# A change to a kernel

A Trainium2 kernel in raw Bass. Each change is traced through the code before it is run; then its result is given, and at the end why.

## The inputs

The reference program's inputs, by name, type and shape:

~~~text
L0_attn_x: float32 [4, 256, 256]
L0_attn_Wq: float32 [256, 256]
L0_attn_Wkv_down: float32 [64, 256]
L0_attn_Wk_up: float32 [256, 64]
L0_attn_Wv_up: float32 [256, 64]
L0_attn_Wo: float32 [256, 256]
L0_ffn_w_fc: float32 [1024, 256]
L0_ffn_w_proj: float32 [256, 1024]
~~~

## The kernel

This version passes the check below. Parts that the changes do not touch are left out, as marked.

~~~python
import concourse.bass as bass
from concourse import mybir
from contextlib import ExitStack
B, T, C, L, H, F = 4, 256, 256, 64, 16, 1024
HD = C // H
P = 128
WINDOW, SINK = 64, 4
TT_ = T // P
CC = C // P
FC = F // P
G = 4
NT = H // G
BLK = 64
LN_EPS, FFN_EPS = 1e-5, 1e-6
BIAS_ROWS = BLK + 2 * H + SINK
MASKED = -(2.0 ** 100)
NORM = 2.0 ** 8
KV_SCALE = 2.0 ** -6
LEAST = 2.0 ** -32
N_SUM = 1
UPPER, LOWER = slice(0, 2), slice(2, 5)
def layer_kernel(nc, x, wq, wkv, wku, wvu, wo, wfc, wproj, c_idf, c_idb, c_mask0, c_mask1,
# ... lines 23 to 25 left out
    ALU = mybir.AluOpType
    ACT = mybir.ActivationFunctionType
    AX = mybir.AxisListType
    ctx = ExitStack()
    with ctx:
        def sb(name, shape, dt):
            return ctx.enter_context(nc.sbuf_tensor(name, shape, dt))
        def sem(name):
            return ctx.enter_context(nc.semaphore(name))
        def flat(t):
            return t.rearrange("p a n -> p (a n)")
# ... lines 37 to 93 left out
        xn = sb("xn", [P, TT_, C], fp32)
        xh = sb("xh", [P, TT_, C], fp16)
        xl = sb("xl", [P, TT_, C], fp16)
        xhT = sb("xhT", [P, 3, TT_, CC, P], fp16)
        xlT = sb("xlT", [P, 3, TT_, CC, P], fp16)
        lat = sb("lat", [P, T], fp16)
        latS = sb("latS", [P, H, SINK], fp16)
        QH = sb("QH", [P, 2, 2, T], fp16)
        QL = sb("QL", [P, 2, 2, T], fp16)
        KH = sb("KH", [P, NT, T], fp16)
        KL = sb("KL", [P, NT, T], fp16)
        BDH = sb("BDH", [P, 2, H * SINK], fp16)
        BDL = sb("BDL", [P, 2, H * SINK], fp16)
        V = sb("V", [P, 2, 3, H // 2, 3, HD], fp32)
        pair_ones = sb("pair_ones", [P, 3, HD], fp32)
        vs = sb("vs", [2 * H * SINK, H // 2, HD], fp32)
        vsones = sb("vsones", [2 * H * SINK, H // 2, HD], fp32)
        mx = sb("mx", [P, TT_, H], fp32)
        smx = sb("smx", [P, TT_, H], fp32)
        mm = sb("mm", [P, TT_, H], fp32)
        mhl = sb("mhl", [P, TT_, 2, H], bf16)
        E = sb("E", [P, G, NT, T], fp32)
        ES = sb("ES", [2 * H * SINK, T], fp32)
        rden = sb("rden", [P, CC, T], fp32)
        y = sb("y", [P, CC, T], fp32)
        yhT = sb("yhT", [P, CC, T], fp16)
        ylT = sb("ylT", [P, CC, T], fp16)
        xres = sb("xres", [P, TT_, C], fp32)
        att = sb("att", [P, TT_, C], fp32)
        ffn = sb("ffn", [P, TT_, C], fp32)
        xff = sb("xff", [P, TT_, C], fp32)
        ob = sb("ob", [P, TT_, C], fp32)
        gl = sb("gl", [P, 2, TT_, F], fp32)
        sth = sb("sth", [P, TT_, 2, 6], fp32)
        mvh = sb("mvh", [P, TT_, 2], fp32)
        veh = sb("veh", [P, TT_], fp32)
        rsh = sb("rsh", [P, TT_], fp32)
        a2 = sb("a2", [P, TT_], fp32)
        gh = sb("gh", [P, TT_, F], fp16)
        glo = sb("glo", [P, TT_, F], fp16)
        ghT = sb("ghT", [P, TT_, FC, P], fp16)
        gloT = sb("gloT", [P, TT_, FC, P], fp16)
        ring = [ctx.enter_context(nc.psum_tensor(f"ring{i}", [P, 2, 512], fp32)) for i in range(3)]
        aux = ctx.enter_context(nc.psum_tensor("aux", [P, 512], fp32))
        acc = ctx.enter_context(nc.psum_tensor("acc", [P, 512], fp32))
        ps_wq, ps_wkv = ring[2][:, 1, :], aux[:, T:T + CC * L]
        ps_wo, ps_wku, ps_wvu = ring[1][:, 0, :], ring[1][:, 1, 0:C], ring[1][:, 1, C:2 * C]
        def stage(name, per):
            return sem(name), per
        ld_id = sem("ld_id"); ld_front = sem("ld_front"); ld_const = sem("ld_const"); ld_wf = sem("ld_wf"); ld_wp = sem("ld_wp")
        ld_w = [sem(f"ld_w{n}") for n in ("q", "kv", "ku", "vu", "o")]
        ld_x = stage("ld_x", 16); ld_res = stage("ld_res", 16); st_out = stage("st_out", 16)
        memsets = sem("memsets"); ones_ok = sem("ones_ok"); wsq_ok = sem("wsq_ok")
        N_SET = 9
        N_FRONT, N_CONST = 16 * 6, 16 * 3
        w_tr = sem("w_tr"); w_ev = sem("w_ev"); w_lo = sem("w_lo"); w_sq = sem("w_sq"); w_sqtot = sem("w_sqtot")
        bounds = sem("bounds"); rsqs = sem("rsqs"); roots = sem("roots"); scales = sem("scales"); undo = sem("undo")
        w_abs = [sem(f"w_abs{n}") for n in range(2)]; w_tot = sem("w_tot"); means = sem("means"); w_thr = sem("w_thr"); w_sign = [sem(f"w_sign{n}") for n in range(2)]; w_tern = sem("w_tern")
        dve_pro = sem("dve_pro")
        tr_x = sem("tr_x"); xh_0 = sem("xh_0"); xl_0 = sem("xl_0"); mm_lat = stage("mm_lat", 1); mm_q = stage("mm_q", 1)
        mm_k = stage("mm_k", 1); mm_v = stage("mm_v", 1)
        xh_ok = stage("xh_ok", 1); xl_ok = stage("xl_ok", 1); xT_ok = stage("xT_ok", 2 * 16)
        lath_ok = stage("lath_ok", 2); latl_ok = stage("latl_ok", 2); qh_ok = stage("qh_ok", 1); q_ok = stage("q_ok", 1)
        kh_ok = stage("kh_ok", 1); kl_ok = stage("kl_ok", 1); bdh_ok = stage("bdh_ok", 2); bdl_ok = stage("bdl_ok", 2)
        v_ok = stage("v_ok", 1); vs_ok = stage("vs_ok", 1)
        st1_ok = stage("st1_ok", TT_); var1 = stage("var1", TT_); ve1_ok = stage("ve1_ok", 1); rstd1 = stage("rstd1", 1); xn_ok = stage("xn_ok", TT_)
        row2 = stage("row2", 4); a1_ok = stage("a1_ok", 1)
        s1 = stage("s1", 4); red1 = stage("red1", 4); red1s = stage("red1s", 1)
        mm_ok = stage("mm_ok", 1); m_ok = stage("m_ok", 2); mT = stage("mT", 1); mT_ok = stage("mT_ok", 1)
        s2 = stage("s2", 4); s2s = stage("s2s", 1); ex = stage("ex", 4); exs = stage("exs", 1)
        pv = stage("pv", CC); rden_ok = stage("rden_ok", CC); y_ok = stage("y_ok", CC)
        yh_ok = stage("yh_ok", CC); yl_ok = stage("yl_ok", CC); mm_wo = stage("mm_wo", 1)
        fc = stage("fc", TT_); gelu = stage("gelu", TT_); gT_ok = [stage(f"gT_ok{i}", 32) for i in range(TT_)]; gh_ok = stage("gh_ok", TT_); glo_ok = stage("glo_ok", TT_)
        sth_ok = stage("sth_ok", 2 * TT_); varh = stage("varh", TT_); row_h = stage("row_h", 2); a2_ok = stage("a2_ok", 1)
        pr = stage("pr", TT_); ffn_ok = stage("ffn_ok", TT_)
        fcT_ok = sem("fcT_ok"); prT_ok = sem("prT_ok"); sparks = sem("sparks"); last_xa = sem("last_xa"); mm_last = sem("mm_last"); last_ok = sem("last_ok"); last_out = sem("last_out")
        att_ok = stage("att_ok", 1); xa_ok = stage("xa_ok", 1); o_ok = stage("o_ok", 1)
        def wait(eng, st, b, k=None):
            s, per = st
            v = b * per + (per if k is None else k)
            if v > 0:
                eng.wait_ge(s, v)
        def lat_bank(f):
            return slot("lat", f)[:, 0, 0:T] if f > 1 else aux[:, 0:T]
        x_v = x.rearrange("b (i p) c -> b p i c", p=P)
        out_v = out.rearrange("b (i p) c -> b p i c", p=P)
        def projection_slots(f):
            return [("f_q", f, 0, [(q_ok, f, 1)]), ("f_k", f, 0, [(kl_ok, f, 1)]),
                    ("f_v", f, 0, [(v_ok, f, 1), (vs_ok, f, 1), (red1s, f, 1)])]
        def maxima_slot(f, r):
            return [("f_p1", f, r, [(red1, f, r + 1)])]
        def score_slots(b, rounds):
            return [("p2", b, r, [(ex, b, r + 1)]) for r in rounds]
        def fc_slot(a, i):
            return [("fc", a, i, [(gelu, a, i + 1)])]
        ORDER = [("f_tr", 0, 0, [])] + projection_slots(0)
# ... lines 190 to 206 left out
        AT = {(name, b, i): n for n, (name, b, i, _) in enumerate(ORDER)}
        def slot(name, b, i=0):
            return ring[(AT[(name, b, i)] + 2) % 3]
        block = ctx.enter_context(nc.Block())
        @block.sync
        def _(sp):
            sp.dma_start(xin[:], x_v[0]).then_inc(ld_x[0], 16)
            sp.dma_start(idf[:], c_idf).then_inc(ld_id, 16)
            for w, dst, n in ((wku, wku_r, 2), (wvu, wvu_r, 3)):
                for d in range(2):
                    sp.dma_start(dst[:, :, d, :], w.rearrange("(c p) k -> p c k", p=P)).then_inc(ld_w[n], 16)
            sp.dma_start(wfc_r[:], wfc.rearrange("(c p) k -> p c k", p=P)).then_inc(ld_wf, 16)
            for dst, src in ((gmask, c_gmask), (vsmask, c_vsmask), (idb, c_idb), (mask0, c_mask0),
                             (mask1, c_mask1), (msink, c_msink)):
                view = dst[:].bitcast(mybir.dt.uint16) if dst.dtype == bf16 else dst[:]
                sp.dma_start(view, src).then_inc(ld_front, 16)
            sp.dma_start(wpr_r[:], wproj.rearrange("(c p) k -> p c k", p=P)).then_inc(ld_wp, 16)
            for dst, src in ((mov, c_mov), (bias, c_bias), (vsones, c_vsones)):
                view = dst[:].bitcast(mybir.dt.uint16) if dst.dtype == bf16 else dst[:]
                sp.dma_start(view, src).then_inc(ld_const, 16)
            def rows_turned(n):
                wait(sp, mm_q, n - 3)
                wait(sp, fc, n - 3)
                for ok, src, dst in ((xh_ok, xh, xhT), (xl_ok, xl, xlT)):
                    wait(sp, ok, n - 1)
                    sp.dma_start_transpose(dst[:, n % 3].rearrange("p i c n -> p (i c) n"), flat(src)).then_inc(xT_ok[0], 16)
            def hidden_high_turned(b, i):
                wait(sp, pr, b - 1, i + 1)
                wait(sp, gh_ok, b, i + 1)
                sp.dma_start_transpose(ghT[:, i], gh[:, i, :]).then_inc(gT_ok[i][0], 16)
            def hidden_low_turned(b, i):
                wait(sp, glo_ok, b, i + 1)
                sp.dma_start_transpose(gloT[:, i], glo[:, i, :]).then_inc(gT_ok[i][0], 16)
            def first_turned():
                sp.wait_ge(w_tern, 1)
                sp.dma_start_transpose(fcT[:].rearrange("p k c n -> p (k c) n"), tern[:, 0]).then_inc(fcT_ok, 16)
            def second_turned():
                sp.wait_ge(w_tern, 1 + CC)
                sp.dma_start_transpose(prT[:].rearrange("p c k n -> p (c k) n"), tern[:, 1]).then_inc(prT_ok, 16)
            for b in range(B):
                if b:
                    hidden_high_turned(b - 1, 0)
                    hidden_high_turned(b - 1, 1)
                    hidden_low_turned(b - 1, 0)
                    hidden_low_turned(b - 1, 1)
                else:
                    rows_turned(1)
                    first_turned()
                    second_turned()
                if b + 2 < B:
                    rows_turned(b + 2)
                if b == B - 1:
                    for i in range(TT_):
                        hidden_high_turned(b, i)
                        hidden_low_turned(b, i)
                wait(sp, xa_ok, b - 1)
                sp.dma_start(xres[:], x_v[b]).then_inc(ld_res[0], 16)
                if b:
                    wait(sp, o_ok, b - 1)
                    sp.dma_start(out_v[b - 1], ob[:]).then_inc(st_out[0], 16)
            for i in range(TT_):
                sp.wait_ge(last_ok, i + 1)
                sp.dma_start(out_v[B - 1][:, i, :], ob[:, i, :]).then_inc(last_out, 16)
            wait(sp, st_out, B - 2)
            sp.wait_ge(last_out, 16 * TT_)
        @block.gpsimd
        def _(pool):
# ... lines 274 to 280 left out
            pool.wait_ge(memsets, N_SET)
            def norms(k, part):
                pool.wait_ge(bounds, k + 1)
                nc.gpsimd.tensor_tensor(rsq[:, part], sq[:, part], neghalf[:, part], ALU.pow).then_inc(rsqs, 1)
                pool.wait_ge(rsqs, k + 1)
                nc.gpsimd.tensor_tensor(root[:, part], sq[:, part], rsq[:, part], ALU.mult).then_inc(roots, 1)
            def row_factor(n):
                wait(pool, var1, n)
                nc.gpsimd.tensor_scalar(ve1[:], mv1[:, :, 1], LN_EPS, None, ALU.add).then_inc(ve1_ok[0], 1)
                wait(pool, ve1_ok, n)
                nc.gpsimd.tensor_tensor(rs1[:], ve1[:], neghalf[:, 0:TT_], ALU.pow).then_inc(rstd1[0], 1)
            def second_row_factor(n):
                wait(pool, rstd1, n)
                nc.gpsimd.tensor_tensor(vr[:], mv1[:, :, 1], rs1[:], ALU.mult).then_inc(row2[0], 1)
                wait(pool, row2, n, 1)
                nc.gpsimd.tensor_tensor(vn[:], vr[:], rs1[:], ALU.mult).then_inc(row2[0], 1)
                wait(pool, row2, n, 2)
                nc.gpsimd.tensor_scalar(ve2[:], vn[:], FFN_EPS, None, ALU.add).then_inc(row2[0], 1)
                wait(pool, row2, n, 3)
                wait(pool, a1_ok, n - 2)
                nc.gpsimd.tensor_tensor(rs2[:, n % 2, :], ve2[:], neghalf[:, 0:TT_], ALU.pow).then_inc(row2[0], 1)
            def first_scale(f):
                wait(pool, row2, f)
                wait(pool, gelu, f - 2)
                pool.wait_ge(means, 1)
                nc.gpsimd.tensor_scalar(a1[:, f % 2, :], rs2[:, f % 2, :], gam[:, 0:1], None, ALU.mult).then_inc(a1_ok[0], 1)
            def second_scale(b):
                wait(pool, varh, b)
                nc.gpsimd.tensor_scalar(veh[:], mvh[:, :, 1], FFN_EPS, None, ALU.add).then_inc(row_h[0], 1)
                wait(pool, row_h, b, 1)
                nc.gpsimd.tensor_tensor(rsh[:], veh[:], neghalf[:, 0:TT_], ALU.pow).then_inc(row_h[0], 1)
                wait(pool, row_h, b, 2)
                wait(pool, ffn_ok, b - 1)
                if b == 0:
                    pool.wait_ge(means, 4)
                nc.gpsimd.tensor_scalar(a2[:], rsh[:], gam2[:, 0:1], None, ALU.mult).then_inc(a2_ok[0], 1)
            def residual(b):
                wait(pool, ffn_ok, b)
                wait(pool, ld_res, b)
                nc.gpsimd.tensor_tensor(xff[:], ffn[:], xres[:], ALU.add).then_inc(xa_ok[0], 1)
            def result(b):
                wait(pool, xa_ok, b)
                wait(pool, att_ok, b)
                wait(pool, st_out, b - 1)
                nc.gpsimd.tensor_tensor(ob[:], att[:], xff[:], ALU.add).then_inc(o_ok[0], 1)
            row_factor(0)
            norms(0, UPPER)
            second_row_factor(0)
            norms(1, LOWER)
            row_factor(1)
            second_row_factor(1)
            for b in range(B):
                if b + 1 < B:
                    first_scale(b)
                if b + 2 < B:
                    row_factor(b + 2)
                    second_row_factor(b + 2)
                if b:
                    second_scale(b - 1)
                if b == B - 2:
                    first_scale(B - 1)
                if b:
                    residual(b - 1)
                    result(b - 1)
            second_scale(B - 1)
        @block.scalar
        def _(act):
            act.dma_start(wq_r[:], wq.rearrange("(c p) k -> p c k", p=P)).then_inc(ld_w[0], 16)
            act.dma_start(wkv_r[:], wkv).then_inc(ld_w[1], 16)
            act.dma_start(wo_r[:], wo.rearrange("(c p) k -> p c k", p=P)).then_inc(ld_w[4], 16)
            for n, w in enumerate((wq_r, wkv_r, wku_r, wvu_r, wo_r)):
                act.wait_ge(ld_w[n], 32 if n in (2, 3) else 16)
                if n == 0:
                    act.wait_ge(wsq_ok, 1)
                once = w[:, :, 0, :] if len(w.shape) == 4 else w[:] if len(w.shape) == 3 else w[:].unsqueeze(1)
                rows, a, k = once.shape
                nc.scalar.activation(junk[0:rows, n, 0:a * k].rearrange("p (a k) -> p a k", a=a), once, ACT.Square, accum_out=wsq[0:rows, n, 0:1]).then_inc(w_sq, 1)
            def next_rows(n):
                wait(act, xn_ok, n - 1)
                act.dma_start(xin[:], x_v[n]).then_inc(ld_x[0], 16)
            def down_weights():
                act.wait_ge(scales, 1)
                act.wait_ge(w_tr, 1)
                nc.scalar.activation(wkvT[:, 0], ps_wkv.rearrange("p (c l) -> p c l", c=CC).unsqueeze(2).to_broadcast([P, CC, 2, L]), ACT.Copy, scale=sc[:, 1:2]).then_inc(w_ev, 1)
            def query_weights():
                nc.scalar.activation(flat(wqT[:, 0]), ps_wq, ACT.Copy, scale=sc[:, 0:1]).then_inc(w_ev, 1)
            def up_weights():
                act.wait_ge(scales, 2)
                act.wait_ge(w_tr, 2)
                act.wait_ge(memsets, N_SET)
                for e in range(2):
                    nc.scalar.activation(wkT[:, 0, e, :, e, :], ps_wku.rearrange("p (m e d) -> p m e d", e=2, d=HD)[:, :, e, :],
                                         ACT.Copy, scale=sc[:, 2:3]).then_inc(w_ev, 1)
                nc.scalar.activation(wvT[:, 0], ps_wvu, ACT.Copy, scale=sc[:, 3:4]).then_inc(w_ev, 1)
            def output_weights():
                act.wait_ge(w_tr, 3)
                nc.scalar.activation(woT[:, 0], ps_wo.rearrange("p (c k) -> p c k", c=CC), ACT.Copy, scale=sc[:, 4:5]).then_inc(w_ev, 1)
            def weight_signs(n):
                act.wait_ge((ld_wf, ld_wp)[n], 16)
                nc.scalar.activation(signs[:, n], flat((wfc_r, wpr_r)[n]), ACT.Sign).then_inc(w_sign[n], 1)
# ... lines 381 to 387 left out
            def hidden(b, i):
                wait(act, fc, b, i + 1)
                if i == 0:
                    wait(act, a1_ok, b)
                    wait(act, glo_ok, b - 2)
                    wait(act, varh, b - 2)
                nc.scalar.activation(gl[:, b % 2, i, :], flat(slot("fc", b, i)), ACT.Gelu, scale=a1[:, b % 2, i:i + 1]).then_inc(gelu[0], 1)
            def first_rows_high():
                act.wait_ge(tr_x, 1)
                nc.scalar.activation(xhT[:, 0], slot("f_tr", 0)[:, 0, :].rearrange("p (i c n) -> p i c n", i=TT_, c=CC), ACT.Copy).then_inc(xh_0, 1)
            def rows_high(n):
                wait(act, xn_ok, n)
                wait(act, xT_ok, n - 2)
                nc.scalar.activation(xh[:], xn[:], ACT.Copy).then_inc(xh_ok[0], 1)
            def hidden_high(b, i):
                wait(act, gelu, b, i + 1)
                if b == 0:
                    act.wait_ge(means, 2)
                wait(act, gT_ok[i], b - 1)
                nc.scalar.activation(gh[:, i, :], gl[:, b % 2, i, :], ACT.Copy, scale=gam_r[:, 0:1]).then_inc(gh_ok[0], 1)
            def sink_exponentials(b):
                wait(act, s2s, b)
                wait(act, pv, b - 1)
                nc.scalar.activation(ES[:], aux[:, 0:T], ACT.Exp, scale=un[:, 0:1]).then_inc(exs[0], 1)
# ... lines 412 to 418 left out
            def latents_high(f):
                wait(act, mm_lat, f)
                wait(act, mm_v, f - 1)
                nc.scalar.activation(lat[:], lat_bank(f), ACT.Copy).then_inc(lath_ok[0], 1)
                nc.scalar.activation(latS[:], lat_bank(f)[:, 0:SINK].unsqueeze(1).to_broadcast([P, H, SINK]),
                                     ACT.Copy).then_inc(lath_ok[0], 1)
            def queries_high(f):
                wait(act, mm_q, f)
                wait(act, q_ok, f - 2)
                nc.scalar.activation(flat(QH[:, f % 2]), slot("f_q", f)[:, 0, :], ACT.Copy).then_inc(qh_ok[0], 1)
            def keys_high(f):
                wait(act, mm_k, f)
                wait(act, s2, f - 1)
                nc.scalar.activation(flat(KH), flat(slot("f_k", f)), ACT.Copy, scale=KV_SCALE).then_inc(kh_ok[0], 1)
            def values_moved(f):
                wait(act, mm_v, f)
                wait(act, pv, f - 2)
                nc.scalar.activation(V[:, f % 2].rearrange("p j m s d -> p (j m) s d")[:, :, 0:3:2, :], flat(slot("f_v", f))[:, 0:3 * C]
                                     .rearrange("p (m s d) -> p m s d", s=2, d=HD), ACT.Copy, scale=KV_SCALE).then_inc(v_ok[0], 1)
            def attended_high(b, c):
                wait(act, y_ok, b, c + 1)
                if c == 0:
                    wait(act, mm_wo, b - 1)
                nc.scalar.activation(yhT[:, c, :], y[:, c, :], ACT.Copy).then_inc(yh_ok[0], 1)
# ... lines 443 to 449 left out
            def attended(b):
                wait(act, mm_wo, b)
                wait(act, o_ok, b - 1)
                nc.scalar.activation(att[:], acc[:].rearrange("p (i c) -> p i c", i=TT_), ACT.Copy, scale=un[:, 1:2]).then_inc(att_ok[0], 1)
            def table_ahead(b, function):
                done = 2 * b + (function == ACT.Exp)
                if done:
                    act.wait_ge(sparks, done)
                nc.scalar.activation(spark[:, 1:2], spark[:, 0:1], function).then_inc(sparks, 1)
# ... lines 459 to 503 left out
                    keys_high(f)
                    values_moved(f)
                    table_ahead(b, ACT.Gelu)
                    attended_high(b, 0)
                    hidden(b, 0)
                    attended_high(b, 1)
                    hidden_high(b, 0)
                    hidden(b, 1)
                    hidden_high(b, 1)
                    if f == B - 1:
                        hidden(f, 0)
                        hidden(f, 1)
                    table_ahead(b, ACT.Exp)
                else:
                    attended_high(b, 0)
                    attended_high(b, 1)
        @block.vector
        def _(dve):
            pro = [0]
            def did_pro(ins):
                pro[0] += 1
                ins.then_inc(dve_pro, 1)
            def settle_pro():
                dve.wait_ge(dve_pro, pro[0])
            def squared_norms(k, part):
                dve.wait_ge(w_sqtot, k + 1)
                nc.vector.tensor_scalar(sq[:, part], acc[:, 0:10].rearrange("p (a c) -> p a c", a=5)[:, part, 0], LEAST, None, ALU.max).then_inc(bounds, 1)
            def scale_factors(k, part):
                dve.wait_ge(rsqs, k + 1)
                nc.vector.tensor_scalar(sc[:, part], rsq[:, part], NORM, None, ALU.mult).then_inc(scales, 1)
            def undo_factors():
                dve.wait_ge(roots, 2)
                did_pro(nc.vector.tensor_scalar(rr[:, 0:1], root[:, 0:1], root[:, 2:3], 1.0 / (NORM ** 2 * HD ** 0.5), ALU.mult, ALU.mult))
                did_pro(nc.vector.tensor_scalar(rr[:, 1:2], root[:, 4:5], root[:, 3:4], NORM ** -2, ALU.mult, ALU.mult))
                settle_pro()
                nc.vector.tensor_scalar(un[:], rr[:], root[:, 1:2], 1.0 / (NORM * KV_SCALE), ALU.mult, ALU.mult).then_inc(undo, 1)
            def low(ev, k, lo, src, hi):
                dve.wait_ge(w_ev, ev)
                nc.vector.scalar_tensor_tensor(out=lo, in0=src, scalar=sc[0:src.shape[0], k:k + 1], in1=hi,
                                               op0=ALU.mult, op1=ALU.subtract).then_inc(w_lo, 1)
            def down_weights_low():
                dve.wait_ge(scales, 1)
                for d in range(2):
                    low(1, 1, wkvT[:, 1, :, d, :], ps_wkv.rearrange("p (c l) -> p c l", c=CC), wkvT[:, 0, :, d, :])
            def query_weights_low():
                low(2, 0, flat(wqT[:, 1]), ps_wq, flat(wqT[:, 0]))
            def other_weights_low():
                dve.wait_ge(scales, 2)
                dve.wait_ge(memsets, N_SET)
                for e in range(2):
                    low(4, 2, wkT[0:L, 1, e, :, e, :], ps_wku[0:L].rearrange("p (m e d) -> p m e d", e=2, d=HD)[:, :, e, :], wkT[0:L, 0, e, :, e, :])
                low(5, 3, wvT[0:L, 1], ps_wvu[0:L], wvT[0:L, 0])
                low(6, 4, woT[:, 1], ps_wo.rearrange("p (c k) -> p c k", c=CC), woT[:, 0])
            def weight_means(n):
                at = slice(n, n + 1)
                dve.wait_ge(w_tot, n + 1)
                did_pro(nc.vector.tensor_reduce(out=gsum[:, at], in_=acc[:, n * N_SUM:(n + 1) * N_SUM], axis=AX.X, op=ALU.add))
                settle_pro()
                nc.vector.tensor_scalar(gam[:, at], gsum[:, at], 1.0 / (F * C), None, ALU.mult).then_inc(means, 1)
                did_pro(nc.vector.tensor_scalar(thr[:, at], gsum[:, at], 1.0 / (F * C), FFN_EPS, ALU.mult, ALU.add))
                if n == 0:
                    did_pro(nc.vector.tensor_scalar(gam_c[:], gsum[:, 0:1], 1.0 / (F * C), LEAST ** 3, ALU.mult, ALU.max))
                settle_pro()
                nc.vector.tensor_scalar(pthr[:, at], thr[:, at], 0.5, None, ALU.mult).then_inc(w_thr, 1)
                dve.wait_ge(means, 2 * n + 1)
                if n == 0:
                    nc.vector.reciprocal(gam_r[:], gam_c[:]).then_inc(means, 1)
                else:
                    nc.vector.tensor_scalar(gam2[:], gam[:, 0:1], gam[:, 1:2], None, ALU.mult).then_inc(means, 1)
            def first_ternary():
                dve.wait_ge(w_abs[0], N_SUM)
                dve.wait_ge(w_thr, 1)
                nc.vector.scalar_tensor_tensor(out=tern[:, 0], in0=flat(wfc_r), scalar=pthr[:, 0:1], in1=signs[:, 0],
                                               op0=ALU.is_gt, op1=ALU.mult).then_inc(w_tern, 1)
            def second_ternary():
                dve.wait_ge(w_abs[1], N_SUM)
                dve.wait_ge(w_thr, 2)
                for c in range(CC):
                    did_pro(nc.vector.scalar_tensor_tensor(out=tern2[:, c * F:(c + 1) * F], in0=wpr_r[:, c, :], scalar=pthr[:, 1:2],
                                                           in1=signs[:, 1, c * F:(c + 1) * F], op0=ALU.is_gt, op1=ALU.mult,
                                                           accum_out=tsum[:, c:c + 1]))
                settle_pro()
                did_pro(nc.vector.tensor_scalar(tmean[:], tsum[:], 1.0 / F, None, ALU.mult))
                settle_pro()
                for c in range(CC):
                    nc.vector.tensor_scalar(tern[:, 1, c * F:(c + 1) * F], tern2[:, c * F:(c + 1) * F], tmean[:, c:c + 1], None,
                                            ALU.subtract).then_inc(w_tern, 1)
            def row_stats(n):
                wait(dve, ld_x, n)
                for i in range(TT_):
                    nc.vector.bn_stats(st1[:, i, :], xin[:, i, :]).then_inc(st1_ok[0], 1)
                wait(dve, st1_ok, n)
                wait(dve, row2, n - 1)
                for i in range(TT_):
                    nc.vector.bn_aggr(mv1[:, i, :], st1[:, i, :]).then_inc(var1[0], 1)
            def row_norm(n):
                wait(dve, rstd1, n)
                wait(dve, var1, n)
                if n:
                    dve.wait_ge(tr_x, 1)
                wait(dve, xh_ok, n - 2)
                wait(dve, xl_ok, n - 2)
                for i in range(TT_):
                    nc.vector.tensor_scalar(xn[:, i, :], xin[:, i, :], mv1[:, i, 0:1], rs1[:, i:i + 1],
                                            ALU.subtract, ALU.mult).then_inc(xn_ok[0], 1)
            def first_rows_low():
                dve.wait_ge(xh_0, 1)
                nc.vector.tensor_tensor(xlT[:, 0], slot("f_tr", 0)[:, 0, :].rearrange("p (i c n) -> p i c n", i=TT_, c=CC), xhT[:, 0], ALU.subtract).then_inc(xl_0, 1)
            def rows_low(n):
                wait(dve, xn_ok, n)
                wait(dve, xh_ok, n - 1)
                wait(dve, xT_ok, n - 2)
                nc.vector.tensor_tensor(xl[:], xn[:], xh[:], ALU.subtract).then_inc(xl_ok[0], 1)
            def latents_low(f):
                wait(dve, lath_ok, f)
                nc.vector.tensor_tensor(lat[L:P], lat_bank(f)[L:P], lat[L:P], ALU.subtract).then_inc(latl_ok[0], 1)
                nc.vector.tensor_tensor(latS[L:P], lat_bank(f)[L:P, 0:SINK].unsqueeze(1).to_broadcast([L, H, SINK]), latS[L:P], ALU.subtract).then_inc(latl_ok[0], 1)
            def queries(f):
                wait(dve, qh_ok, f)
                nc.vector.tensor_tensor(flat(QL[:, f % 2]), slot("f_q", f)[:, 0, :], flat(QH[:, f % 2]), ALU.subtract).then_inc(q_ok[0], 1)
            def keys_low(f):
                wait(dve, kh_ok, f)
                nc.vector.scalar_tensor_tensor(out=flat(KL), in0=flat(slot("f_k", f)), scalar=KV_SCALE,
                                               in1=flat(KH), op0=ALU.mult, op1=ALU.subtract).then_inc(kl_ok[0], 1)
# ... lines 628 to 636 left out
            def sink_values(f):
                wait(dve, v_ok, f)
                wait(dve, pv, f - 1, 1)
                nc.vector.scalar_tensor_tensor(out=vs[:], in0=slot("f_v", f)[:, 1, C:C + P].rearrange("p (h d) -> p h d", d=HD), scalar=KV_SCALE,
                                               in1=vsmask[:].unsqueeze(2).to_broadcast([P, H // 2, HD]), op0=ALU.mult, op1=ALU.mult).then_inc(vs_ok[0], 1)
            def sink_row_maxima(f):
                wait(dve, v_ok, f)
                nc.vector.tensor_reduce(out=flat(smx), in_=slot("f_v", f)[:, 1, 512 - TT_ * H * SINK:512].rearrange("p (h s) -> p h s", s=SINK),
                                        axis=AX.X, op=ALU.max).then_inc(red1s[0], 1)
            def maxima(f, r):
                wait(dve, s1, f, r + 1)
                i, gp = divmod(r, 2)
                nc.vector.tensor_reduce(out=mx[:, i, 8 * gp:8 * gp + 8], in_=slot("f_p1", f, r)[:].rearrange("p a (t k) -> p (a t) k", t=NT),
                                        axis=AX.X, op=ALU.max).then_inc(red1[0], 1)
# ... lines 651 to 660 left out
            def maxima_moved(b):
                wait(dve, mT, b)
                wait(dve, s2, b - 1)
                nc.vector.tensor_copy(mov[BLK:BLK + 2 * H, :], aux[BLK:BLK + 2 * H, 0:T // 2].bitcast(bf16)).then_inc(mT_ok[0], 1)
            def hidden_stats(b, i):
                wait(dve, gelu, b, i + 1)
                for j in range(2):
                    nc.vector.bn_stats(sth[:, i, j, :], gl[:, b % 2, i, 512 * j:512 * j + 512]).then_inc(sth_ok[0], 1)
                wait(dve, sth_ok, b, 2 * i + 2)
                if i == 0:
                    wait(dve, a2_ok, b - 1)
                nc.vector.bn_aggr(mvh[:, i, :], flat(sth[:, i])).then_inc(varh[0], 1)
            def hidden_low(b, i):
                wait(dve, gh_ok, b, i + 1)
                wait(dve, gT_ok[i], b - 1)
                nc.vector.scalar_tensor_tensor(out=glo[:, i, :], in0=gl[:, b % 2, i, :], scalar=gam_r[:, 0:1],
                                               in1=gh[:, i, :], op0=ALU.mult, op1=ALU.subtract).then_inc(glo_ok[0], 1)
            def normalised(b, c):
                wait(dve, pv, b, c + 1)
                o = (acc, aux)[c]
                nc.vector.reciprocal(rden[:, c, :], o[:, T:2 * T]).then_inc(rden_ok[0], 1)
                wait(dve, rden_ok, b, c + 1)
                if c == 0:
                    wait(dve, yl_ok, b - 1)
                    wait(dve, yh_ok, b - 1)
                nc.vector.tensor_tensor(y[:, c, :], o[:, 0:T], rden[:, c, :], ALU.mult).then_inc(y_ok[0], 1)
            def attended_low(b, c):
                wait(dve, yh_ok, b, c + 1)
                if c == 0:
                    wait(dve, mm_wo, b - 1)
                nc.vector.tensor_tensor(ylT[:, c, :], y[:, c, :], yhT[:, c, :], ALU.subtract).then_inc(yl_ok[0], 1)
            def last_sum(b, i):
                wait(dve, pr, b, i + 1)
                wait(dve, a2_ok, b)
                wait(dve, ld_res, b)
                wait(dve, o_ok, b - 1)
                nc.vector.scalar_tensor_tensor(out=xff[:, i, :], in0=slot("F2", b)[:, i, 0:C], scalar=a2[:, i:i + 1],
                                               in1=xres[:, i, :], op0=ALU.mult, op1=ALU.add).then_inc(last_xa, 1)
            def last_result(b, i):
                dve.wait_ge(mm_last, i + 1)
                wait(dve, st_out, b - 1)
                dve.wait_ge(last_xa, TT_)
                nc.vector.scalar_tensor_tensor(out=ob[:, i, :], in0=(aux, acc)[i][:, 0:C], scalar=un[:, 1:2],
                                               in1=xff[:, i, :], op0=ALU.mult, op1=ALU.add).then_inc(last_ok, 1)
            row_stats(0)
            squared_norms(0, UPPER)
            row_norm(0)
            scale_factors(0, UPPER)
            down_weights_low()
            squared_norms(1, LOWER)
            first_rows_low()
            scale_factors(1, LOWER)
            query_weights_low()
            latents_low(0)
            other_weights_low()
            row_stats(1)
            dve.wait_ge(ld_front, N_FRONT)
            queries(0)
            sink_keys(0, False)
            keys_low(0)
            maxima(0, 0)
            sink_values(0)
            sink_row_maxima(0)
            maxima(0, 1)
            maxima(0, 2)
            maxima(0, 3)
            row_maxima(0)
            sink_keys(0, True)
            undo_factors()
            dve.wait_ge(ld_const, N_CONST)
            for b in range(B):
                f, a = b + 1, b - 1
                maxima_moved(b)
                if b:
                    hidden_low(a, 0)
                    if f < B:
                        latents_low(f)
                    hidden_low(a, 1)
                    if b + 2 < B:
                        row_stats(b + 2)
                    hidden_stats(a, 0)
                    if b + 2 < B:
                        row_norm(b + 2)
                    hidden_stats(a, 1)
                    if b + 2 < B:
                        rows_low(b + 2)
                else:
                    row_norm(1)
                    weight_means(0)
                    rows_low(1)
                    first_ternary()
                    weight_means(1)
                    row_stats(2)
                    latents_low(1)
                    row_norm(2)
                    second_ternary()
                    rows_low(2)
                if f < B:
                    queries(f)
                    sink_keys(f, False)
                    keys_low(f)
                    sink_keys(f, True)
                    normalised(b, 0)
                    sink_values(f)
                    sink_row_maxima(f)
                    maxima(f, 0)
                    maxima(f, 1)
                    normalised(b, 1)
                    attended_low(b, 0)
                    attended_low(b, 1)
                    maxima(f, 2)
                    maxima(f, 3)
                    row_maxima(f)
                else:
                    hidden_stats(b, 0)
                    hidden_stats(b, 1)
                    hidden_low(b, 0)
                    hidden_low(b, 1)
                    normalised(b, 0)
                    normalised(b, 1)
                    attended_low(b, 0)
                    attended_low(b, 1)
                    for i in range(TT_):
                        last_sum(b, i)
                    for i in range(TT_):
                        last_result(b, i)
        @block.tensor
        def _(pe):
            N_LO = 7
            HALVES = ((0, 0), (0, 1), (1, 0))
            taken = [0]
            def take(name, b, i=0):
                n = taken[0]
                taken[0] += 1
                assert ORDER[n][:3] == (name, b, i), (ORDER[n][:3], name, b, i)
                if n >= 3:
                    for st, at, k in ORDER[n - 3][3]:
                        wait(pe, st, at, k)
                    if n == 3:
                        pe.wait_ge(xl_0, 1)
                return ring[(n + 2) % 3]
            def kept_busy(n, bank):
                pe.wait_ge(ones_ok, 1)
                for _ in range(n):
                    nc.tensor.matmul(bank[:, 0:P], ones[:], ones[:], start=True, stop=True)
            def weights_in():
                pe.wait_ge(ld_id, 16)
                pe.wait_ge(ld_w[0], 16)
                for c in range(CC):
                    for h in range(CC):
                        nc.tensor.transpose(ps_wq[:, c * C + h * P:c * C + (h + 1) * P], wq_r[:, h, c * P:(c + 1) * P], idf[:])
                pe.wait_ge(ld_w[1], 16)
                for c in range(CC):
                    last = nc.tensor.transpose(ps_wkv[:, c * L:(c + 1) * L], wkv_r[:, c * P:(c + 1) * P], idf[0:L, 0:L])
                last.then_inc(w_tr, 1)
                weight_norms(0, UPPER)
                for n, (w, dst) in enumerate(((wku_r, ps_wku), (wvu_r, ps_wvu))):
                    pe.wait_ge(ld_w[2 + n], 32)
                    for h in range(CC):
                        last = nc.tensor.transpose(dst[:, h * P:(h + 1) * P], w[:, h].rearrange("p d l -> p (d l)"), idf[:])
                last.then_inc(w_tr, 1)
                pe.wait_ge(ld_w[4], 16)
                for c in range(CC):
                    for h in range(CC):
                        last = nc.tensor.transpose(ps_wo[:, c * C + h * P:c * C + (h + 1) * P], wo_r[:, h, c * P:(c + 1) * P], idf[:])
                last.then_inc(w_tr, 1)
            def weight_norms(k, part):
                pe.wait_ge(w_sq, part.stop)
                if k:
                    pe.wait_ge(bounds, k)
                nc.tensor.matmul(acc[:, 2 * part.start:2 * part.stop], ones[:], flat(wsq[:, part]), start=True, stop=True).then_inc(w_sqtot, 1)
            def weight_totals(n):
                pe.wait_ge(w_abs[n], N_SUM)
                pe.wait_ge(bounds, 2)
                if n:
                    pe.wait_ge(w_thr, n)
                nc.tensor.matmul(acc[:, n * N_SUM:(n + 1) * N_SUM], ones[:], wsum[:, n, :], start=True, stop=True).then_inc(w_tot, 1)
            def transposed_rows():
                s = take("f_tr", 0)
                for i in range(TT_):
                    wait(pe, xn_ok, 0, i + 1)
                    for c in range(CC):
                        last = nc.tensor.transpose(s[:, 0, i * C + c * P:i * C + (c + 1) * P], xn[:, i, c * P:(c + 1) * P], idf[:])
                last.then_inc(tr_x, 1)
            def latents(f):
                if f == 0:
                    pe.wait_ge(xh_0, 1)
                    pe.wait_ge(xl_0, 1)
                    pe.wait_ge(w_lo, 2)
                wait(pe, xT_ok, f - 1)
                if f == 1:
                    wait(pe, exs, 0)
                o = take("lat", f)[:, 0, 0:T] if f > 1 else aux[:, 0:T]
                for n, (x_half, w_half) in enumerate(HALVES):
                    for c in range(CC):
                        last = nc.tensor.matmul(o.rearrange("p (i n) -> p i n", i=TT_), wkvT[:, w_half, c].rearrange("p d l -> p (d l)"), (xhT, xlT)[x_half][:, f % 3, :, c, :],
                                                start=(n == 0 and c == 0), stop=(n == 2 and c == CC - 1))
                last.then_inc(mm_lat[0], 1)
            def q_products(f):
                if f == 0:
                    pe.wait_ge(w_ev, 2)
                s = take("f_q", f)
                for u in range(2):
                    for n, (x_half, w_half) in enumerate(((0, 0), (1, 0), (0, 1))):
                        if f == 0 and u == 0 and w_half:
                            pe.wait_ge(w_lo, 3)
                        for c in range(CC):
                            last = nc.tensor.matmul(s[:, 0, u * T:(u + 1) * T].rearrange("p (i n) -> p i n", i=TT_),
                                                    wqT[:, w_half, c, u * P:(u + 1) * P], (xhT, xlT)[x_half][:, f % 3, :, c, :],
                                                    start=(n == 0 and c == 0), stop=(n == 2 and c == CC - 1), skip_group_check=True)
                last.then_inc(mm_q[0], 1)
            def k_products(f):
                wait(pe, lath_ok, f)
                wait(pe, latl_ok, f)
                if f == 0:
                    pe.wait_ge(w_lo, N_LO)
                    pe.wait_ge(memsets, N_SET)
                s = take("f_k", f)
                for t in range(NT):
                    for w_half in range(2):
                        last = nc.tensor.matmul(s[:, t // 2, (t % 2) * T:(t % 2 + 1) * T],
                                                wkT[:, w_half, t % 2, t // 2 * G:t // 2 * G + G].rearrange("p g e d -> p (g e d)"), lat[:],
                                                start=(w_half == 0), stop=(w_half == 1), skip_group_check=True)
                last.then_inc(mm_k[0], 1)
            def v_products(f):
                s = take("f_v", f)
                for j in range(3):
                    for w_half in range(2):
                        last = nc.tensor.matmul(s[:, j // 2, (j % 2) * C:(j % 2 + 1) * C], lat[:, BLK * j:BLK * j + P],
                                                wvT[:, w_half], start=(w_half == 0), stop=(w_half == 1), skip_group_check=True)
                for w_half in range(2):
                    for d in range(2):
                        nc.tensor.matmul(s[BLK * d:BLK * d + BLK, 1, C:C + P], latS[:].rearrange("p h s -> p (h s)"), wvT[:, w_half, d * P:(d + 1) * P],
                                         start=(w_half == 0), stop=(w_half == 1), skip_group_check=True)
                sink_maxima(f, s[:, 1, 512 - TT_ * H * SINK:512]).then_inc(mm_v[0], 1)
            def sink_maxima(f, o):
                if f == 0:
                    pe.wait_ge(ld_front, N_FRONT)
                wait(pe, qh_ok, f)
                wait(pe, bdh_ok, f)
                nc.tensor.matmul(o[:, 0:H * SINK], idb[:], msink[:], start=True, stop=False, skip_group_check=True)
                for i in range(TT_):
                    for u in range(2):
                        last = nc.tensor.matmul(o[:, i * H * SINK:(i + 1) * H * SINK], QH[:, f % 2, u, i * P:(i + 1) * P], BDH[:, u, :],
                                                start=False, stop=(u == 1), skip_group_check=True)
                return last
            def window_maxima(f, r):
                if r == 0:
                    wait(pe, qh_ok, f)
                    wait(pe, kh_ok, f)
                s = take("f_p1", f, r)
                i, gp = divmod(r, 2)
                for a in range(2):
                    nc.tensor.matmul(s[:, a, :].rearrange("p (t k) -> p t k", t=NT), idb[:],
                                     (mask0, mask1)[i][:].unsqueeze(1).to_broadcast([P, NT, P]), start=True, stop=False, skip_group_check=True)
                for t in range(NT):
                    for q0, n, k0 in (((0, P, 0),), ((P, BLK, BLK), (P + BLK, BLK, P)))[i]:
                        for a in range(2):
                            g = 32 * (2 * gp + a)
                            last = nc.tensor.matmul(s[q0 % P:q0 % P + n, a, P * t:P * t + P], QH[g:g + 32, f % 2, t // 2, q0:q0 + n], KH[g:g + 32, t, k0:k0 + P],
                                                    start=False, stop=True, skip_group_check=True)
                last.then_inc(s1[0], 1)
# ... lines 923 to 1017 left out
                if c == 0:
                    wait(pe, vs_ok, b)
                    wait(pe, v_ok, b)
                    wait(pe, exs, b)
                    wait(pe, att_ok, b - 1)
                    wait(pe, ffn_ok, min(b - 1, B - 3))
                    if b + 1 < B:
                        wait(pe, latl_ok, b + 1)
                    for part, w in enumerate((vs, vsones)):
                        for d, o in enumerate((acc, aux)):
                            nc.tensor.matmul(o[:, part * T:(part + 1) * T], w[d * n:(d + 1) * n].rearrange("p h d -> p (h d)"), ES[d * n:(d + 1) * n],
                                             start=(part == 0), stop=False, skip_group_check=True)
                for s in range(2):
                    for q0, m, j in ((0, P, 0), (P, BLK, 1), (P + BLK, BLK, 2)):
                        for part in range(2):
                            for k in range(4):
                                t, g = 2 * c + s, k
                                w = pair_ones[:, s:s + 2, :] if part else V[:, b % 2, j, 4 * c + k, s:s + 2, :]
                                last = nc.tensor.matmul((acc, aux)[c][32 * k:32 * k + 32, part * T + q0:part * T + q0 + m], w.rearrange("p a d -> p (a d)"),
                                                        E[:, g, t, q0:q0 + m], start=False, stop=True, skip_group_check=True)
                last.then_inc(pv[0], 1)
            def output_product(b):
                wait(pe, yh_ok, b)
                wait(pe, yl_ok, b)
                for j in range(TT_):
                    for n, (y_half, w_half) in enumerate(HALVES):
                        for c in range(CC):
                            last = nc.tensor.matmul(acc[:, j * C:(j + 1) * C], (yhT, ylT)[y_half][:, c, j * P:(j + 1) * P], woT[:, w_half, c, :],
                                                    start=(n == 0 and c == 0), stop=(n == 2 and c == CC - 1), skip_group_check=True)
                last.then_inc(mm_wo[0], 1)
            def last_output_product(b):
                for c in range(CC):
                    wait(pe, yh_ok, b, c + 1)
                    wait(pe, yl_ok, b, c + 1)
                    if c == 0:
                        wait(pe, y_ok, b)
                    for j, o in enumerate((aux, acc)):
                        for n, (y_half, w_half) in enumerate(HALVES):
                            last = nc.tensor.matmul(o[:, 0:C], (yhT, ylT)[y_half][:, c, j * P:(j + 1) * P], woT[:, w_half, c, :],
                                                    start=(n == 0 and c == 0), stop=(n == 2 and c == CC - 1), skip_group_check=True)
                        if c == CC - 1:
                            last.then_inc(mm_last, 1)
            kept_busy(8, ring[0][:, 0, :])
            weights_in()
            transposed_rows()
            weight_norms(1, LOWER)
            kept_busy(3, ring[0][:, 0, :])
            latents(0)
            q_products(0)
            k_products(0)
            v_products(0)
            for r in range(4):
                window_maxima(0, r)
                kept_busy(2, aux)
            weight_totals(0)
            kept_busy(4, aux)
            for b in range(B):
                f, a = b + 1, b - 1
                maxima_transposed(b)
                if 0 < b and f < B:
                    latents(f)
                sink_scores(b)
                if 0 < b and f < B:
                    window_scores_paired(b, 0)
                    q_products(f)
                    window_scores_paired(b, 1)
                    second_product(a, 0, acc[:, 0:C])
                    second_product(a, 1, acc[:, C:2 * C])
                else:
                    window_scores(b, 0)
                    if b == 0:
                        weight_totals(1)
                    window_scores(b, 1)
                    window_scores(b, 2)
                    if b:
                        bank = take("F2", a)
                        for i in range(TT_):
                            second_product(a, i, bank[:, i, 0:C])
                    window_scores(b, 3)
                    if b == 0:
                        latents(1)
                        q_products(1)
                if f < B:
                    k_products(f)
                    values(b, 0)
                    v_products(f)
                    window_maxima_paired(f, 0)
                    values(b, 1)
                    fc_tile(b, 0)
                    window_maxima_paired(f, 1)
                    fc_tile(b, 1)
                    if f == B - 1:
                        fc_tile(f, 0)
# ... lines 1111 to 1119 left out
def shape_constants():
    import numpy as np
    def bf16_bits(a):
        return (np.ascontiguousarray(a, np.float32).view(np.uint32) >> 16).astype(np.uint16)
# ... lines 1124 to 1133 left out
    k["c_msink"] = bf16_bits(np.tile(sink[0:P], (1, H)))
# ... lines 1135 to 1146 left out
    mov[0:BLK] = np.tile(np.eye(BLK), (1, T // BLK))
# ... lines 1148 to 1156 left out
_INS = ["L0_attn_x", "L0_attn_Wq", "L0_attn_Wkv_down", "L0_attn_Wk_up", "L0_attn_Wv_up", "L0_attn_Wo",
        "L0_ffn_w_fc", "L0_ffn_w_proj"]
def kernel(**inputs):
# ... lines 1160 to 1165 left out
    for name, a in {**given, **shape_constants()}.items():
        arrays[f"in_{name}"] = a
        args.append(nc.dram_tensor(f"in_{name}", a.shape, mybir.dt.from_np(a.dtype), kind="ExternalInput").ap())
    args.append(nc.dram_tensor("out_0", (B, T, C), mybir.dt.float32, kind="ExternalOutput").ap())
# ... lines 1170 to 1173 left out
~~~

## The check

Each version is built for the chip and then run in the instruction-level simulator with its race detector on. The run must end, and the outputs must be finite and agree with the reference within bounds. A version can fail by a data race, a semaphore race, a deadlock, NaN or inf, wrong values, a read of memory that it has not written, or a refusal by the build. The simulator fills memory that was never written with NaN and refuses most reads of bytes that still belong to an earlier tile. The race detector takes semaphore waits and drains, with what follows from them, as order. Queue order serves between TensorE's matmuls and transposes, except in the row-tile case below; on another engine it does not order a compute instruction's write after an earlier compute instruction's read, whatever the distance. It also counts as data races, when nothing orders them, two engines on one PSUM bank and 32-partition quadrant, reads included; two matmuls from different row tiles of one tiling mode into one bank and quadrant; and two Pool instructions in which different Q7 cores both read or both write the same 16 partitions, the cores being counted from each operand's start partition. A wait on an engine's compute instruction covers its earlier compute instructions. Most reads of SBUF or PSUM bytes last written under another tensor's name are refused, padding included.

## Change 1, to the kernel above

~~~diff
--- before.py
+++ after.py
@@ -137,7 +137,7 @@
         aux = ctx.enter_context(nc.psum_tensor("aux", [P, 512], fp32))
         acc = ctx.enter_context(nc.psum_tensor("acc", [P, 512], fp32))
         ps_wq, ps_wkv = ring[2][:, 1, :], aux[:, T:T + CC * L]
-        ps_wo, ps_wku, ps_wvu = ring[1][:, 0, :], ring[1][:, 1, 0:C], ring[1][:, 1, C:2 * C]
+        ps_wo, ps_wku, ps_wvu = ring[0][:, 1, :], ring[1][:, 0, 0:C], ring[1][:, 1, 0:C]
         def stage(name, per):
             return sem(name), per
         ld_id = sem("ld_id"); ld_front = sem("ld_front"); ld_const = sem("ld_const"); ld_wf = sem("ld_wf"); ld_wp = sem("ld_wp")
@@ -325,8 +325,8 @@
                 nc.gpsimd.tensor_tensor(ob[:], att[:], xff[:], ALU.add).then_inc(o_ok[0], 1)
             row_factor(0)
             norms(0, UPPER)
+            norms(1, LOWER)
             second_row_factor(0)
-            norms(1, LOWER)
             row_factor(1)
             second_row_factor(1)
             for b in range(B):
@@ -547,12 +547,14 @@
                     low(1, 1, wkvT[:, 1, :, d, :], ps_wkv.rearrange("p (c l) -> p c l", c=CC), wkvT[:, 0, :, d, :])
             def query_weights_low():
                 low(2, 0, flat(wqT[:, 1]), ps_wq, flat(wqT[:, 0]))
-            def other_weights_low():
+            def key_weights_low():
                 dve.wait_ge(scales, 2)
                 dve.wait_ge(memsets, N_SET)
                 for e in range(2):
                     low(4, 2, wkT[0:L, 1, e, :, e, :], ps_wku[0:L].rearrange("p (m e d) -> p m e d", e=2, d=HD)[:, :, e, :], wkT[0:L, 0, e, :, e, :])
+            def value_weights_low():
                 low(5, 3, wvT[0:L, 1], ps_wvu[0:L], wvT[0:L, 0])
+            def output_weights_low():
                 low(6, 4, woT[:, 1], ps_wo.rearrange("p (c k) -> p c k", c=CC), woT[:, 0])
             def weight_means(n):
                 at = slice(n, n + 1)
@@ -706,13 +708,15 @@
             squared_norms(0, UPPER)
             row_norm(0)
             scale_factors(0, UPPER)
+            squared_norms(1, LOWER)
             down_weights_low()
-            squared_norms(1, LOWER)
             first_rows_low()
             scale_factors(1, LOWER)
             query_weights_low()
+            key_weights_low()
             latents_low(0)
-            other_weights_low()
+            value_weights_low()
+            output_weights_low()
             row_stats(1)
             dve.wait_ge(ld_front, N_FRONT)
             queries(0)
@@ -786,7 +790,7 @@
                         last_result(b, i)
         @block.tensor
         def _(pe):
-            N_LO = 7
+            N_KV, N_LO = 6, 7
             HALVES = ((0, 0), (0, 1), (1, 0))
             taken = [0]
             def take(name, b, i=0):
@@ -798,6 +802,8 @@
                         wait(pe, st, at, k)
                     if n == 3:
                         pe.wait_ge(xl_0, 1)
+                    if n == 4:
+                        pe.wait_ge(w_lo, N_LO)
                 return ring[(n + 2) % 3]
             def kept_busy(n, bank):
                 pe.wait_ge(ones_ok, 1)
@@ -819,6 +825,7 @@
                     for h in range(CC):
                         last = nc.tensor.transpose(dst[:, h * P:(h + 1) * P], w[:, h].rearrange("p d l -> p (d l)"), idf[:])
                 last.then_inc(w_tr, 1)
+            def output_weights_in():
                 pe.wait_ge(ld_w[4], 16)
                 for c in range(CC):
                     for h in range(CC):
@@ -873,7 +880,7 @@
                 wait(pe, lath_ok, f)
                 wait(pe, latl_ok, f)
                 if f == 0:
-                    pe.wait_ge(w_lo, N_LO)
+                    pe.wait_ge(w_lo, N_KV)
                     pe.wait_ge(memsets, N_SET)
                 s = take("f_k", f)
                 for t in range(NT):
@@ -1061,7 +1068,8 @@
             weights_in()
             transposed_rows()
             weight_norms(1, LOWER)
-            kept_busy(3, ring[0][:, 0, :])
+            output_weights_in()
+            kept_busy(2, ring[0][:, 0, :])
             latents(0)
             q_products(0)
             k_products(0)
~~~

### Trace

1. Hunks in order.
- H1: `ps_wo` moves from ring[1] bank 0 to ring[0] bank 1; `ps_wku` moves to ring[1] bank 0, columns 0:256; `ps_wvu` to ring[1] bank 1, columns 0:256.
- H2: Pool runs `norms(1, LOWER)` before `second_row_factor(0)`; `bounds`, `rsqs`, `roots`, `row2`.
- H3: `other_weights_low` is split into key, value and output parts; `w_lo`, `w_ev`.
- H4: DVE runs `squared_norms(1)` before `down_weights_low`, and `key_weights_low` before `latents_low(0)`.
- H5: `N_KV = 6`.
- H6: `take` waits `w_lo >= 7` at n == 4.
- H7: the Wo transposes become `output_weights_in`; third `w_tr`.
- H8: `k_products(0)` waits `w_lo >= 6`.
- H9: PE calls `output_weights_in()` after `weight_norms(1)`; `kept_busy` goes from 3 to 2.

2. Slots. `take` returns `ring[(n + 2) % 3]`: n=0 f_tr ring[2], n=1 f_q ring[0], n=2 f_k ring[1], n=3 f_v ring[2], n=4 the first f_p1 slot ring[0]. `w_lo` in the new DVE order: down 1, 2; query 3; key 4, 5; value 6; output 7. `w_ev`: down 1, query 2, key 3, 4, value 5, output 6, the numbers that the `low` calls wait for. The ACT prologue order is left out (lines 459 to 503).

3. ring[0] bank 1, now `ps_wo`. Writer: four fp32 transposes covering columns 0:512, behind `ld_w[4]`. ACT reads behind `w_tr >= 3`, and the third increment is still the last Wo transpose, since `transposed_rows` increments `tr_x` and `weight_norms` increments `w_sqtot`. DVE reads behind `w_ev >= 6`, so the two readers do not overlap. Does PE overwrite it early? `kept_busy(2, ring[0][:, 0, :])` and `q_products(0)` (`s[:, 0, ...]`) use bank 0 only. The first later writer is `window_maxima(0, 0)`, `s[:, a, :]` with a = 1, and its `take` at n == 4 waits `w_lo >= 7`, which is the DVE read and follows the ACT read through `w_ev >= 6`. That wait closes it.

4. ring[0] bank 0. `queries_high(0)` reads bank 0 while bank 1 may be read for Wo. The Trainium skill, page "PSUM — Partial Sum Buffer", says collisions go by bank and quadrant and that different banks run clean. `take` at n == 4 also waits for ORDER[1], `q_ok`.

5. ring[1]. Transposes of Wk_up fill bank 0 columns 0:256 and those of Wv_up fill bank 1 columns 0:256, h = 0, 1; `w_tr` 2 sits on the last. ACT reads both behind `w_tr >= 2`. DVE reads bank 0 behind `w_ev >= 4`, after both ACT key copies, while ACT's value copy is on bank 1. DVE reads bank 1 behind `w_ev >= 5`. `k_products(0)` writes both banks (`s[:, t // 2, ...]`) and reads `wkT`; `w_lo >= 6` is the value low part, the last DVE reader, and a wait on it covers the key parts. `v_products(0)` reads `wvT[:, 1]`, whose partitions 0:L are written by that same instruction, and is issued behind the same wait.

6. `woT`. Its first PE reader is `output_product(0)`, issued after `take` n == 4, so both halves are covered by `w_lo >= 7`.

7. `acc` and the norms. `weight_norms(1)` writes acc[:, 4:10] behind `bounds >= 1`; `squared_norms(1)` reads behind `w_sqtot >= 2`; `weight_totals` waits `bounds >= 2`. All three waits stand unchanged. On DVE `squared_norms(1)` writes `sq[:, 2:5]`, disjoint from `sq[:, 0:2]` and from what its new neighbours `scale_factors(0)` and `down_weights_low` touch. PE reaches `w_sqtot` 2 needing `xn_ok` 2 (`row_norm(0)`, earlier on DVE), `w_sq >= 5` and `bounds >= 1`, none of which needs `w_lo`.

8. Pool order. `norms(1)` waits `bounds >= 2`, which DVE now gives earlier and which needs from Pool only `ones_ok`, `wsq_ok`, `rstd1` and `rsqs` 1, all earlier. `row2` for n = 0 is needed by `row_stats(1)`, after `scale_factors(1)`, so no cycle forms. New neighbours: the `root[:, 0:2]` product is followed by the `rsq[:, 2:5]` power. It reads `sq[:, 0:2]`, `rsq[:, 0:2]`; the second writes `rsq[:, 2:5]` and reads `sq[:, 2:5]`, `neghalf`. The columns are disjoint and every operand is sliced `[:, ...]`, so each core keeps its own 16 partitions. `second_row_factor(0)` reads `mv1`, `rs1` behind `rstd1`, and `row_factor(1)` follows only after `var1`, which follows `row2`.

9. Can DVE and ACT block each other? `key_weights_low` now waits `w_ev >= 4` before `latents_low(0)`. If ACT issues `up_weights` before `latents_high(0)`, it needs `scales >= 2`, `w_tr >= 2`, `memsets`, all given before the DVE wait. If it issues it after, it also needs `mm_lat`, which needs `xh_0`, for which DVE has waited earlier, and `xl_0`, `w_lo >= 2`, again earlier on DVE. The count `w_ev` 4 must precede `k_products(0)` in the passing code (`w_lo >= 7`), so `up_weights` cannot sit behind `keys_high(0)`; `queries_high(0)` needs `mm_q`, which needs only `w_lo >= 3`. No placement closes a cycle.

10. Can the later `w_tr` 3 block ACT? `output_weights` waits for it; PE gives it after `weight_norms(1)`, needing `w_sq >= 5`, `xn_ok`, `bounds` 1, `ld_w[4]`. These come from the five squares at the head of ACT, from DVE and from DMA, not from any ACT copy after them. `w_lo` 7 at n == 4 needs `latents_low(0)`, whose `mm_lat` is earlier on PE.

11. aux, columns 256:384 `ps_wkv` and 0:256 the latents. `latents(0)` writes behind `w_lo >= 2`, the last reader of `ps_wkv`. `latents_low(0)` reads behind `lath_ok`. The next aux writer, `kept_busy(2, aux)`, comes after `k_products(0)` waited `latl_ok`.

12. ring[2]. `ps_wq` is bank 1, f_tr bank 0. `v_products(0)` writes both, behind `xl_0` and behind `w_lo >= 6`, which covers the query low part (3).

13. Semaphore values. `w_lo` is incremented by DVE alone, `w_tr` by PE alone, `rsqs` and `roots` by Pool alone, in the same k order, so each wait value is met by one instruction. Accumulation bits: the first writers of both ring[0] banks in `window_maxima` and each group in `k_products` open with `start=True`. PSUM use stays at 8 banks.

14. Weighing. No fault follows from the printed lines. The riskiest new access is `window_maxima(0, 0)` overwriting ring[0] bank 1 while Wo is evacuated, closed by `if n == 4: pe.wait_ge(w_lo, N_LO)`; next is `k_products(0)` over ring[1], closed by `w_lo >= N_KV`. The ACT order is left out, and steps 9 and 10 show no cycle for its placements. The version is expected to pass.

Verdict before the run: it passes the check (chance of passing: 88 in 100).

### Result

The version passed the check. It also gave the right result on a Trainium2 chip.

## Why change 1 passed

A near version failed with a data race:

~~~text
PsumBankConflict: PSUM bank conflict (core 0): DVE READ(ring1) and the earlier Activation READ(ring1) both use PSUM bank 3, partitions 0-31, and nothing orders them: the earlier instruction is Activation instruction #15 and engine DVE is only synchronized with Activation instructions through #14.
Prior Instruction I-307 : ACT Activation out=[dt.float16@wvT_set:[[512, 128], [1, 256]]] in=[dt.float32@ring1_set+768:[[1024, 128], [1, 256]], 0, dt.float32@sc_set+3:[[5, 128], [1, 1]], 0] func=ActivationFunctionType.Copy  update:S[w_ev]++1
[cut]
~~~

From that version to this one:

~~~diff
--- before.py
+++ after.py
@@ -138,5 +138,5 @@
         acc = ctx.enter_context(nc.psum_tensor("acc", [P, 512], fp32))
         ps_wq, ps_wkv = ring[2][:, 1, :], aux[:, T:T + CC * L]
-        ps_wo, ps_wku, ps_wvu = ring[0][:, 1, :], ring[1][:, 1, 0:C], ring[1][:, 1, C:2 * C]
+        ps_wo, ps_wku, ps_wvu = ring[0][:, 1, :], ring[1][:, 0, 0:C], ring[1][:, 1, 0:C]
         def stage(name, per):
             return sem(name), per
~~~

The place most likely to break is ring[1]. In the kernel before the change, `other_weights_low` stood after `latents_low(0)` on DVE; the change moves `key_weights_low` ahead of it, and its only wait on the ACT copies is `w_ev >= 4`. By the numbers in the `low` calls, ACT's value copy gives `w_ev` 5, so it can still be running while DVE reads `ps_wku`.

The line `ps_wo, ps_wku, ps_wvu = ring[0][:, 1, :], ring[1][:, 0, 0:C], ring[1][:, 1, 0:C]` keeps it right: keys in bank 0 of ring[1], values in bank 1, so the two reads use different banks.

The near version kept both in `ring[1][:, 1, ...]`. Its message names I-307, the copy into `wvT` from `ring1_set+768`, that is 512 + 256, the old `ps_wvu`. DVE is synchronized only through ACT #14, the instruction just before that copy, which in `up_weights` is the second key copy. The DVE reader is cut from the message; `low(4, 2, ...)` is the only printed DVE read of ring[1] that stands before the wait `w_ev >= 5`. The rule comes from the Trainium skill, page "PSUM — Partial Sum Buffer": two engines on one bank and quadrant collide, reads against reads and disjoint columns included.

In the kernel before the change the same layout passed, likely because `latents_low(0)` waits `lath_ok`, which would cover the value copy; the ACT order is left out.

The trace in hindsight. The forecast was right. Step 5 decided it: DVE reads bank 0 behind `w_ev >= 4` while ACT's value copy sits on bank 1. Step 14 ranked the Wo overwrite as the riskiest access; the near version kept the wait that closes that overwrite and failed by the read against read on ring[1], which step 14 did not list. Steps 9 and 10 rested on the left-out ACT order and argued over its possible placements; the pass settles that no cycle forms. The `w_ev` numbers of step 2 were taken from the `low` calls, not from the ACT order.

To carry over. When a VectorE read of PSUM is moved earlier in raw Bass, list the ScalarE reads issued after the instruction its wait covers and check that none uses the same bank and quadrant, even on disjoint columns, unless something orders it after the VectorE read.
